# A change to a kernel

A Trainium2 kernel in raw Bass for eight cores. Each change is traced through the code before it is run; then its result is given, and at the end why.

## The inputs

From the reference program:

~~~python
kernel_name = 'mk_macaron_d2_jaxref_r8_9ea596'
~~~

The reference program's inputs, by name, type and shape, before any split over the cores:

~~~text
L0_attn_x: float32 [32, 256, 128]
L0_attn_w_qkv: float32 [384, 128]
L0_attn_w_proj: float32 [128, 128]
L0_attn_b_proj: float32 [128]
L0_ffn_W_r: float32 [128, 128]
L0_ffn_W_k: float32 [128, 128]
L0_ffn_W_v: float32 [128, 128]
L0_ffn_mu_r: float32 [128]
L0_ffn_mu_k: float32 [128]
L1_attn_W_qkv: float32 [128, 3072]
L1_attn_b_qkv: float32 [3072]
L1_attn_W_out: float32 [1024, 128]
L1_attn_b_out: float32 [128]
L1_ffn_weight: float32 [128, 128]
L1_ffn_alpha: float32 [1]
L1_ffn_bias: float32 [128]
~~~

## The kernel

This version passes the check below. Parts that the changes do not touch are left out, as marked.

~~~python
from contextlib import ExitStack
import numpy as np
import concourse.bass as bass
import concourse.mybir as mybir
from concourse.bass_utils import run_bass_kernel_spmd
F32 = mybir.dt.float32
F32R = mybir.dt.float32r
ALU = mybir.AluOpType
ACT = mybir.ActivationFunctionType
AX_X = mybir.AxisListType.X
CORES = 8
BATCH, S, C = 32, 256, 128
NB = BATCH // CORES
P = 128
J = S // P
H, D = 16, 64
HD = H * D
PAIRS = H // 2
# ... lines 19 to 31 left out
NEVER = 1e6
DVE_PIECES = (0, 1, 4, 5)
NORM, UPDATE = "dve", "dve"
WARM_GAP, WARM_SHARE = 0.3, 0.6
# ... lines 36 to 41 stand in the diff
    if value > 0:
        eng.wait_ge(sem, value)
class Pair:
    def __init__(self, n):
        self.n = n
        self.b, self.pr = divmod(n, PAIRS)
        self.slot = n % 2
        self.at = n % SLOTS
# ... lines 50 to 54 left out
def macaron_kernel(nc, x_in, w_qkv0, w_proj0, b_proj0, W_r, W_k, W_v, mu_r, mu_k,
                   W_qkv1, b_qkv1, W_out1, b_out1, w_tern, alpha, bias_tern, pos_t, x_out):
    ctx = ExitStack()
    with ctx:
        def sb(name, shape, dt=F32):
            return ctx.enter_context(nc.sbuf_tensor(name, shape, dt))
        def sem(name):
            return ctx.enter_context(nc.semaphore(name))
        def sems(prefix, names):
            return {n: sem(f"{prefix}_{n}") for n in names.split()}
        x = sb("x", [P, NB, J, C])
        ident, ones = sb("ident", [P, P]), sb("ones", [P, P])
        stats = sb("stats", [P, NB, J, 6])
        moments = sb("moments", [P, NB, J, 2])
        var_eps, rstd = sb("var_eps", [P, NB, J]), sb("rstd", [P, NB, J])
        minus_half = sb("minus_half", [P, J])
        w_raw = sb("w_raw", [P, 8, P])
        FR, FK, FV, WQ, WK, WV, WP, TW = range(8)
        wT = sb("wT", [P, 8, P])
        wr_prev, wk_prev = sb("wr_prev", [P, P]), sb("wk_prev", [P, P])
        w_A = sb("w_A", [P, P])
        mu_rows = sb("mu_rows", [2, P])
        mu = sb("mu", [P, 4])
        bqkv_rows = sb("bqkv_rows", [3 * PAIRS, P])
# ... lines 79 to 85 stand in the diff
        work = sb("work", [P, NB, WORK])
        def tile(at, count):
            return work[:, :, at * S:(at + count) * S]
# ... lines 89 to 107 left out
        o_odd, odd_sum = sb("o_odd", [P, 2, J, C]), sb("odd_sum", [P, 2, J, C])
        w1_raw = sb("w1_raw", [P, 3 * HD])
        p1 = w1_raw[:, 0:4 * J * S].rearrange("p (s h c q) -> p s h c q", s=2, h=2, c=J)
        def bank(name, width=1):
            return ctx.enter_context(nc.psum_tensor(name, [P, 512 * width], F32))
        bank0, bank12, bank3, bank45, bank6, bank7 = (
            bank(name, width) for name, width in (("bank0", 1), ("bank12", 2), ("bank3", 1), ("bank45", 2),
                                                  ("bank6", 1), ("bank7", 1)))
        banks = [bank0, bank12[:, 0:512], bank12[:, 512:1024], bank3, bank45[:, 0:512], bank45[:, 512:1024],
                 bank6, bank7]
        def halves(b, w=C):
            return banks[b][:, 0:J * w].rearrange("p (j c) -> p j c", j=J)
        def two(ap):
            return ap.rearrange("p (j c) -> p j c", j=J)
# ... lines 122 to 130 left out
        x_flat = x[:, :, :, :].rearrange("p b j c -> p b (j c)")
        N_CONSTS = 4
        MU_BANK, FR_BANK, FKV_BANK, ATTN0_BANK, TERN_BANK, BQKV_BANK = 2, 6, 3, 3, 3, 3
# ... lines 134 to 172 left out
        def setup_pe(pe):
# ... lines 174 to 176 left out
            pe.transpose(banks[MU_BANK][:, 0:2], mu_rows[:, :], ident[0:2, 0:2]).then_inc(u["mu_ready"], 1)
            pe.transpose(banks[FR_BANK][:, 0:P], w_raw[:, FR, :], ident[:, :]).then_inc(u["ffn_wT_ready"], 1)
            for i, k in enumerate((FK, FV)):
                mm = pe.transpose(banks[FKV_BANK][:, i * P:(i + 1) * P], w_raw[:, k, :], ident[:, :])
            mm.then_inc(u["ffn_wT_ready"], 1)
        def setup_dve(dve):
            dve.wait_ge(u["mu_ready"], 1)
            dve.tensor_copy(mu[:, 0:2], banks[MU_BANK][:, 0:2]).then_inc(u["mu_ready"], 1)
            dve.tensor_scalar(mu[:, 2:4], banks[MU_BANK][:, 0:2], -1.0, 1.0, ALU.mult, ALU.add).then_inc(u["mu_ready"], 1)
            dve.wait_ge(u["mu_ready"], 3)
            dve.wait_ge(u["ffn_wT_ready"], 1)
            for out, share in ((wT[:, FR, :], mu[:, 0:1]), (wr_prev[:, :], mu[:, 2:3])):
                dve.tensor_scalar(out, banks[FR_BANK][:, 0:P], share, None, ALU.mult).then_inc(u["ffn_w_ready"], 1)
        def setup_act(act):
            act.wait_ge(u["mu_ready"], 3)
            act.wait_ge(u["ffn_wT_ready"], 2)
            for out, share in ((wT[:, FK, :], mu[:, 1:2]), (wk_prev[:, :], mu[:, 3:4])):
                act.activation(out, banks[FKV_BANK][:, 0:P], ACT.Copy, scale=share).then_inc(u["ffn_w_ready"], 1)
            act.activation(wT[:, FV, :], banks[FKV_BANK][:, P:2 * P], ACT.Copy, scale=0.25).then_inc(u["ffn_w_ready"], 1)
        N_FFN_W = 5
        def attn0_w_pe(pe):
            pe.wait_ge(u["attn0_w_loaded"], 16 * 2)
            pe.wait_ge(u["ffn_w_ready"], N_FFN_W)
            pe.matmul(banks[ATTN0_BANK][:, 0:P], w_raw[:, WQ, :], w_raw[:, WK, :], start=True, stop=True)
# ... lines 201 to 210 stand in the diff
        def attn0_w_act(act):
            at = banks[ATTN0_BANK]
            act.wait_ge(u["attn0_wT_ready"], 1)
            act.activation(w_A[:, :], at[:, 0:P], ACT.Copy, scale=ATTN0_SCALE).then_inc(u["attn0_w_ready"], 1)
            act.copy(wT[:, WV:WP + 1, :].rearrange("p k c -> p (k c)"), at[:, P:3 * P]).then_inc(u["attn0_w_ready"], 1)
        def tern_abs_dve(dve):
            dve.wait_ge(u["tern_w_loaded"], 16 * 2)
            dve.tensor_reduce(tern[:, 0:1], w_raw[:, TW, :], AX_X, ALU.add,
                              apply_absolute_value=True).then_inc(u["tern_abs"], 1)
        def tern_w_dve(dve):
            at = banks[TERN_BANK]
            count = [0]
            def chained(ins):
                count[0] += 1
# ... lines 225 to 238 stand in the diff
        PIECE = 512
        PIECES = 2 * HD // PIECE
        def w1_piece(i):
# ... lines 242 to 255 left out
        VO_BANK, HALF_PAIRS = 3, PAIRS // 2
        def vo_heads(i):
            half, par = divmod(i, 2)
            return slice(half * PAIRS + par, (half + 1) * PAIRS, 2)
        def vo_turn_pe(half):
            def run(pe):
# ... lines 262 to 266 left out
                for i in range(HALF_PAIRS):
                    at = 2 * HD + (half * HALF_PAIRS + i) * P
                    mm = pe.transpose(banks[VO_BANK][:, i * P:(i + 1) * P], w1_raw[:, at:at + P], ident[:, :])
# ... lines 270 to 310 left out
        def bqkv_act(act):
            act.wait_ge(u["bqkv_T_ready"], 1)
            act.copy(bqkv[:, :, :].rearrange("p z i -> p (z i)"),
                     banks[BQKV_BANK][:, 0:3 * PAIRS]).then_inc(u["bqk_ready"], 1)
        def bv_rows_pe(pe):
            pe.wait_ge(u["bqk_ready"], 1)
            for i in range(PAIRS):
                mm = pe.matmul(banks[BQKV_BANK][:, P:2 * P], bqkv[:, 2, i:i + 1].to_broadcast([P, P]), wout[:, i, :],
                               start=(i == 0), stop=(i == PAIRS - 1))
            mm.then_inc(u["bv_rows_ready"], 1)
        def bout_dve(dve):
            dve.wait_ge(u["bias_loaded"], 16 * 3)
            dve.wait_ge(u["bv_rows_ready"], 1)
            dve.tensor_tensor(bout_b[:, :], bout_b[:, :], banks[BQKV_BANK][:, P:2 * P],
                              ALU.add).then_inc(u["bout_ready"], 1)
        LN = "stats moments var_ready rstd xn_ready t_ready"
        LN_PLAN = (("dve", "stats", 0.57), ("dve", "moments", 0.34), ("pool", "deviation", 1.05),
                   (NORM, "normalise", 1.6 if NORM == "pool" else 0.72), ("pe", "turn", 0.22))
        BIAS_PLAN = (("pool", "bias", 0.74, SIDE),)
        def ln_stats(dve, q, s):
            for j in range(J):
                dve.bn_stats(stats[:, s, j, :], x[:, s, j, :]).then_inc(q["stats"], 1)
        def ln_moments(dve, q, s):
            for j in range(J):
                dve.wait_ge(q["stats"], J * s + j + 1)
                dve.bn_aggr(moments[:, s, j, :], stats[:, s, j, :]).then_inc(q["moments"], 1)
        def ln_deviation(pool, q, s):
            pool.wait_ge(q["moments"], J * (s + 1))
            pool.tensor_scalar(var_eps[:, s, :], moments[:, s, :, 1], EPS, None, ALU.add).then_inc(q["var_ready"], 1)
            pool.wait_ge(q["var_ready"], s + 1)
            pool.tensor_tensor(rstd[:, s, :], var_eps[:, s, :], minus_half[:, :], ALU.pow).then_inc(q["rstd"], 1)
        def ln_normalise(dve, q, s):
            dve.wait_ge(q["rstd"], s + 1)
            for j in range(J):
# ... lines 345 to 351 stand in the diff
            for j in range(J):
                pe.wait_ge(q["xn_ready"], J * s + j + 1)
                mm = pe.transpose(out[:, j, :], xn[:, s, j, :], ident[:, :])
            mm.then_inc(q["t_ready"], 1)
        CHAIN_BANKS = ([(0, 1)] * 5, [(4, 6)] * 5, [(7, 7)] * 5, [(5, 5)] * AWAY + [(7, 7)] * (5 - AWAY))
        def bank_a(s, at):
            return banks[CHAIN_BANKS[s][at][0]][:, 0:S]
        def bank_b(s, at):
            return banks[CHAIN_BANKS[s][at][1]][:, S:2 * S]
# ... lines 361 to 444 left out
        def attn0_layer(at, q, before):
# ... lines 446 to 450 left out
            def pe(eng, step, s):
                A, B = CHAIN_BANKS[s][at]
# ... lines 453 to 494 left out
            def act(eng, step, s):
                A, B = CHAIN_BANKS[s][at]
# ... lines 497 to 507 left out
                elif step == "exp":
                    eng.wait_ge(q["max_ready"], s + 1)
                    for j in range(J):
                        eng.activation(prob[:, s, j * S:(j + 1) * S], halves(B, S)[:, j, :], ACT.Exp,
                                       bias=nmax0[:, s, j:j + 1],
                                       accum_out=den0[:, s, j:j + 1]).then_inc(q["exp_ready"], 1)
                elif step == "turned probs":
                    eng.wait_ge(q["pT_ready"], s + 1)
                    eng.copy(probT[:, s, :], banks[A][:, :]).then_inc(q["pT_copied"], 1)
                elif step == "divide":
                    eng.wait_ge(q["den_ready"], s + 1)
                    eng.wait_ge(q["o_ready"], s + 1)
                    for j in range(J):
                        eng.activation(two(orow[:, s, :])[:, j], two(bank_b(s, at))[:, j], ACT.Copy,
                                       scale=rden0[:, s, j:j + 1]).then_inc(q["o_copied"], 1)
            def dve(eng, step, s):
                if step == "stats":
                    eng.wait_ge(before["updated"], s + 1)
# ... lines 526 to 537 left out
                elif step == "update":
                    eng.wait_ge(q["y_ready"], s + 1)
                    eng.wait_ge(q["bias_added"], s + 1)
                    eng.tensor_tensor(x_flat[:, s, :], x_flat[:, s, :], bank_b(s, at), ALU.add).then_inc(q["updated"], 1)
            def pool(eng, step, s):
                if step == "deviation":
                    ln_deviation(eng, q, s)
                elif step == "normalise":
                    ln_normalise(eng, q, s)
# ... lines 547 to 560 stand in the diff
                    eng.wait_ge(q["xT_ready"], s + 1)
                    for j in range(J):
                        mm = eng.matmul(two(bank_b(s, at))[:, j, :], xT[:, s, 1 + j * P:1 + (j + 1) * P], wT[:, TW, :],
                                        start=True, stop=True)
                    mm.then_inc(q["y_ready"], 1)
            def act(eng, step, s):
                eng.wait_ge(q["t_ready"], s + 1)
                eng.copy(xT[:, s, 1:1 + S], bank_a(s, at)).then_inc(q["xT_ready"], 1)
            def dve(eng, step, s):
                if step == "stats":
                    eng.wait_ge(before["updated"], s + 1)
# ... lines 572 to 591 stand in the diff
            PLAN = LN_PLAN + (("act", "high", 0.38), ("dve", "low", 0.48))
            def pe(eng, step, s):
                enter_banks(eng, s, at)
                turn_tokens(eng, q, s, two(bank_a(s, at)))
            def act(eng, step, s):
                eng.wait_ge(q["t_ready"], s + 1)
# ... lines 598 to 604 stand in the diff
                elif step == "normalise":
                    ln_normalise(eng, q, s)
                elif step == "low":
                    eng.wait_ge(q["x_hi_ready"], s + 1)
                    eng.tensor_tensor(x_lo[:, s, :], bank_a(s, at), x_hi[:, s, :].bitcast(F32),
# ... lines 610 to 618 left out
        a_b = sems("ab", LN + " bias_added xT_ready xA_ready v_ready xA_copied v_copied s_ready "
                              "max_ready exp_ready pT_ready pT_copied den_ready o_ready o_copied y_ready updated")
        t_d = sems("td", LN + " bias_added xT_ready y_ready updated")
        s_e = sems("se", LN + " x_hi_ready x_lo_ready")
        t_f = sems("tf", LN + " bias_added xT_ready y_ready updated")
        layer_sems = (f_a, a_b, f_c, t_d, s_e)
        layers = (ffn_layer(0, f_a, None), attn0_layer(1, a_b, f_a), ffn_layer(2, f_c, a_b), tern_layer(3, t_d, f_c),
# ... lines 626 to 632 stand in the diff
        def apart(t):
            return t.n >= APART_FROM
        def o_bank(t, par):
            return 7 if par and apart(t) else 6
# ... lines 637 to 648 stand in the diff
        def misc_use(t, place):
            for pr, at, what, part, back in MISC_USES:
                if (pr, at) == (t.pr, place) and in_misc(what, t.b - back):
                    return what, part, t.b - back
            return None
        def misc_before(t, place):
            at = [use[:2] for use in MISC_USES].index((t.pr, place)) + len(MISC_USES) * t.b
            for before in range(at - 1, -1, -1):
                b, k = divmod(before, len(MISC_USES))
                _, _, what, part, back = MISC_USES[k]
# ... lines 659 to 674 stand in the diff
        def has_part(engine, name, t):
            if name in ("misc 0", "misc 1"):
                use = misc_use(t, int(name[-1]))
# ... lines 678 to 689 stand in the diff
                return t.exists and not on_dve(t, 1)
            return t.exists
# ... lines 692 to 698 stand in the diff
                return MISC_US[misc_use(t, int(name[-1]))[0]]
            return PART_US["act", "misc"] if engine == "act" else PART_US["dve", "tern"]
        def done(engine, name, n):
            return part_end.get((engine, name, n), NEVER) + HOPS[engine] if n >= 0 else 0.0
        def odd_done(n):
            return done(*(("dve", "odd") if n >= 0 and on_dve(Pair(n), 1) else ("act", "divide odd")), n)
        def misc_done(engine, use):
            return misc_end.get((engine, *use), NEVER) + HOPS[engine]
        def misc_freed(t, place):
            before = misc_before(t, place)
# ... lines 709 to 740 stand in the diff
            if name == "project":
                return max(loaded, done("dve", "sums", n - 1), done("dve", "rest of queries", n - 1),
                           ended.get((SPLITS, PIECES - 1), NEVER) + HOPS["dve"])
            if name == "sums":
                return max(done("act", "split queries", n), done("pool", "rest of keys", n - 2),
# ... lines 746 to 770 left out
            if name == "weigh even":
                free_at = done("dve", "even", n - 1) if n > APART_FROM else odd_done(n - 1)
                return max(done("act", "exp", n), free_at, ended.get((VO, VO_GROUPS), NEVER),
                           misc_done("act", ("values", J * (t.pr // PG) + J - 1, b)))
            if name == "weigh odd":
                free_at = odd_done(n - 1) if apart(t) else done("dve", "even", n)
                if n == APART_FROM:
                    free_at = max(free_at, *(ended.get((s, END), NEVER) + HOPS["dve"] for s in range(NB)))
# ... lines 779 to 784 stand in the diff
                b_2, pr_2 = divmod(n - b - 2, PAIRS - 1)
                return max(done("dve", "odd", n), done("pool", "add odd", b_2 * PAIRS + pr_2))
            return done("act", "divide odd", n)
        ATTN0_W, TERN_W, SPLITS, BIASES, ZEROS, VO = range(NB, NB + 6)
        PARTS = [("pe", "maxima", "turn maxima"), ("pe", "weigh even", "weigh odd"),
                 ("pe", "misc 0", "misc 1"), ("pe", "scores"), ("pe", "project"),
# ... lines 791 to 797 stand in the diff
        CHAINS = LOOP + len(PARTS)
        chain_plan = [[(at, *planned) for at, layer in enumerate(layers) for planned in layer["plan"][s]] for s in range(NB)]
# ... lines 800 to 806 stand in the diff
            ("dve", w1_lo(i), 0.75, SIDE) if i in DVE_PIECES else ("pool", w1_lo(i), 1.3, SIDE))])
        chain_plan.append([(0, *planned) for planned in (
            ("pe", bqkv_pe, 0.1), ("act", bqkv_act, 0.2), ("pe", bv_rows_pe, 1.8), ("dve", bout_dve, 0.3))])
# ... lines 810 to 813 left out
                ("pe", vo_pe(i), 1.2), ("act", vo_hi_act(i), 0.59), ("dve", vo_lo_dve(i), 0.72))])
        for engine, *names in PARTS:
            chain_plan.append([(n, engine, name, part_us(engine, name, Pair(n))) for n in range(LAST_STEP + 1)
# ... lines 817 to 823 stand in the diff
        place, last = [0] * CHAINS, [None] * CHAINS
        ready = [*STARTS, *LOADED] + [0.0] * len(PARTS)
        ended, part_end, misc_end, pe_us = {}, {}, {}, []
        def passed(s, layer, step):
            return (layer, step) not in {planned[::2][:2] for planned in chain_plan[s][place[s]:]}
        def could_begin(s):
# ... lines 830 to 836 left out
            if (s, layer, step) == (0, 0, "keys"):
                begin = max(begin, FIRST_WEIGHTS)
            for chain, at in after.get((s, layer, step), ()):
                begin = max(begin, ended.get((chain, at), NEVER) + HOPS["dve"])
# ... lines 841 to 847 stand in the diff
            return s >= LOOP and chain_plan[s][place[s]][1:3] in (("pe", "maxima"), ("pe", "scores"))
        def order(s):
            layer, engine, step = chain_plan[s][place[s]][:3]
# ... lines 851 to 880 left out
        at, seen = 0.0, False
        for k, (begin, s, layer, step) in enumerate(chain_steps["pe"]):
# ... lines 883 to 900 left out
                    step(eng)
        def o_head(t, par):
# ... lines 903 to 909 stand in the diff
            def project(t):
                if t.pr == 0:
# ... lines 912 to 914 left out
                wait(eng, q["k_sum_ready"], t.n)
                wait(eng, q["q_lo_ready"], t.n)
                cols = slice(t.pr * P, (t.pr + 1) * P)
                for z in range(2):
# ... lines 919 to 921 left out
                    mm = eng.matmul(out, wqk_lo[:, z, cols], x_hi[:, t.b, :], start=False, stop=True)
                mm.then_inc(q["qk_ready"], 1)
            def row_max(t):
# ... lines 925 to 929 left out
                wait(eng, q["mT_copied"], t.n)
                for j in range(J):
                    for par, r in enumerate(HALF):
                        mm = eng.matmul(halves(MAX_BANK[par], S)[:, j, :], q_hi[r, t.at, j * P:(j + 1) * P],
                                        k_hi[r, t.at, :], start=True, stop=True)
                        if j == J - 1:
                            mm.then_inc(q["max_scored"], 1)
            def turn_maxima(t):
                eng.wait_ge(q["max_ready"], t.n + 1)
                eng.transpose(banks[MAX_BANK[0]][0:2 * J, 0:P], nm1[:, t.slot, :], ident[:, :]).then_inc(q["mT_ready"], 1)
            def scores(t):
                if t.n == 0:
                    eng.wait_ge(s_e["x_lo_ready"], 2)
                    eng.wait_ge(layer_sems[AWAY - 1]["updated"], NB)
# ... lines 944 to 948 left out
                for c in range(J):
# ... lines 950 to 952 left out
                    for i, (k_part, q_part) in enumerate(terms):
                        for par, r in enumerate(HALF):
                            mm = eng.matmul(halves(S_BANK[par], S)[:, c, :], k_part[r], q_part[r], start=(i == 0),
                                            stop=(i == len(terms) - 1))
                            if c == J - 1 and i == len(terms) - 1:
                                mm.then_inc(q["scores_ready"], 1)
            def weigh(t, par):
# ... lines 960 to 963 left out
                if par == 0 and t.pr % PG == 0:
                    eng.wait_ge(q["v_copied"], t.b * VG + J * (t.pr // PG + 1))
                if apart(t):
                    if t.n == APART_FROM and par == 1:
                        eng.wait_ge(s_e["x_lo_ready"], NB)
                    wait_o_read(eng, t.back(1), par if t.n > APART_FROM else 1)
# ... lines 970 to 973 left out
                for j in range(J):
                    for c in range(J):
                        mm = eng.matmul(o_head(t, par)[:, j, :], p1[:, t.slot, par, c, j * P:(j + 1) * P],
                                        v1[:, c, 2 * t.pr + par, :], start=(c == 0), stop=(c == J - 1))
                mm.then_inc(q["pv_ready"], 1)
            def misc(t, place):
                what, part, b = misc_use(t, place)
                before = misc_before(t, place)
# ... lines 982 to 984 left out
                else:
                    last, last_part, last_b = before
                    if last == "values":
                        eng.wait_ge(q["v_copied"], last_b * VG + last_part + 1)
# ... lines 989 to 995 stand in the diff
                    g, j = divmod(part, J)
                    heads = slice(g * HG, (g + 1) * HG)
                    toks = slice(j * P, (j + 1) * P)
                    out = banks[MISC][:, :]
# ... lines 1000 to 1002 left out
                    eng.matmul(out, lo, wvo_hi[:, heads, :].rearrange("p h c -> p (h c)"), start=False, stop=True).then_inc(q["v_ready"], 1)
                elif what == "tern turn":
# ... lines 1005 to 1011 stand in the diff
                        mm = eng.matmul(halves(MISC)[:, j, :], xT[:, b, 1 + j * P:1 + (j + 1) * P], wT[:, TW, :],
                                        start=True, stop=True)
                    mm.then_inc(t_f["y_ready"], 1)
            def part(name, t):
                if name == "maxima":
# ... lines 1017 to 1030 left out
        def attn1_act(eng):
            def exp(t):
                eng.wait_ge(q["scores_ready"], 2 * (t.n + 1))
                wait(eng, q["pv_ready"], 2 * (t.n - 1))
                eng.activation(p1[:, t.slot, :, :, :].rearrange("p h c q -> p (h c q)"), bank45[:, :], ACT.Exp,
                               scale=ATTN1_SCALE).then_inc(q["exp_ready"], 1)
            def misc(t, place):
                what, part, b = misc_use(t, place)
                if what == "values":
                    g, j = divmod(part, J)
                    eng.wait_ge(q["v_ready"], b * VG + part + 1)
# ... lines 1042 to 1044 left out
                else:
                    eng.wait_ge(t_f["t_ready"], b + 1)
                    eng.copy(xT[:, b, 1:1 + S], banks[MISC][:, 0:S]).then_inc(t_f["xT_ready"], 1)
            def divide_odd(t):
                eng.wait_ge(q["rden_ready"], 2 * (t.n + 1))
                k = t.n - t.b
                wait(eng, q["odd_added"], k - 1)
                for j in range(J):
                    eng.activation(o_odd[:, k % 2, j, :], o_head(t, 1)[:, j, 0:C], ACT.Copy,
                                   scale=rden1[:, t.slot, 1, j:j + 1]).then_inc(q["odd_divided"], 1)
            def part(name, t):
                if name == "turned maxima":
                    eng.wait_ge(q["mT_ready"], t.n + 1)
                    wait(eng, m_placed[t.slot], 32 * (t.n // 2))
                    eng.copy(m_rows[:, t.slot, :], banks[MAX_BANK[0]][0:2 * J, 0:P]).then_inc(q["mT_copied"], 1)
# ... lines 1060 to 1065 left out
                elif name == "split keys":
                    eng.wait_ge(q["k_sum_ready"], t.n + 1)
                    wait(eng, q["scores_ready"], 2 * (t.n - SLOTS + 1))
                    eng.copy(k_hi[:, t.at, :], k_sum[:, t.slot, :]).then_inc(q["k_hi_ready"], 1)
                elif name == "split queries":
# ... lines 1071 to 1073 left out
                    wait(eng, q["scores_ready"], 2 * (t.n - SLOTS + 1))
                    eng.activation(q_hi[:, t.at, :], halves(QK_BANK, S)[:, 0, :], ACT.Identity,
                                   bias=bqk[:, 0, t.pr:t.pr + 1]).then_inc(q["q_hi_ready"], 1)
# ... lines 1077 to 1082 stand in the diff
                eng.reciprocal(rden1[:, t.slot, par, :], o_head(t, par)[:, :, C]).then_inc(q["rden_ready"], 1)
# ... lines 1084 to 1110 stand in the diff
                elif name == "rest of queries":
                    eng.wait_ge(q["q_hi_ready"], t.n + 1)
                    eng.scalar_tensor_tensor(out=q_lo[:, t.at, :], in0=halves(QK_BANK, S)[:, 0, :],
# ... lines 1114 to 1120 stand in the diff
                    eng.wait_ge(q["q_hi_ready"], t.n + 1)
                    wait(eng, q["k_lo_ready"], t.n - 1)
                    wait(eng, q["k_hi_ready"], t.n - 1)
                    eng.scalar_tensor_tensor(out=k_sum[:, t.slot, :], in0=halves(QK_BANK, S)[:, 1, :],
                                             scalar=bqk[:, 1, t.pr:t.pr + 1], in1=pos[:, :], op0=ALU.add,
                                             op1=ALU.add).then_inc(q["k_sum_ready"], 1)
                elif name in ("even", "odd"):
# ... lines 1128 to 1135 stand in the diff
            wait(eng, q["scores_ready"], 2 * (t.n - SLOTS + 1))
            eng.tensor_tensor(k_lo[:, t.at, :], k_sum[:, t.slot, :], k_hi[:, t.at, :].bitcast(F32),
                              ALU.subtract).then_inc(q["k_lo_ready"], 1)
        def attn1_pool(eng):
            def part(name, t):
# ... lines 1141 to 1144 left out
                    rest_of_keys(eng, t)
                elif name == "add odd":
                    k = t.n - t.b
# ... lines 1148 to 1154 stand in the diff
                                      odd_sum[:, t.b % 2] if t.pr else bout_b[:, :].unsqueeze(1).to_broadcast([P, J, C]),
                                      ALU.add).then_inc(q["odd_added"], 1)
                elif name == "deviation":
# ... lines 1158 to 1165 stand in the diff
                if name == "place maxima":
                    eng.wait_ge(q["mT_copied"], t.n + 1)
                    wait(eng, q["scores_ready"], 2 * (t.n - 1))
                    if t.n == 0:
                        eng.wait_ge(u["max_at_ready"], 3)
                    for par, row in enumerate((0, D)):
                        eng.dma_start(max_row[row:row + 1, t.slot, :].bitcast(F32).rearrange("o (j p) -> o j p", j=J),
# ... lines 1173 to 1180 stand in the diff
        @block.sync
        def _(sp):
            setup_sync(sp)
            run_chains(sp, "sp", attn1_sync(sp))
            sp.wait_ge(stored, 16 * NB)
# ... lines 1186 to 1226 left out
~~~

## The check

Each version is built for the chip and then run in the instruction-level simulator with its race detector on. The run must end, and the outputs must be finite and agree with the reference within bounds. A version can fail by a data race, a semaphore race, a deadlock, NaN or inf, wrong values, a read of memory that it has not written, or a refusal by the build. The simulator fills memory that was never written with NaN and refuses most reads of bytes that still belong to an earlier tile. The race detector takes semaphore waits and drains, with what follows from them, as order. Queue order serves between TensorE's matmuls and transposes, except in the row-tile case below; on another engine it does not order a compute instruction's write after an earlier compute instruction's read, whatever the distance. It also counts as data races, when nothing orders them, two engines on one PSUM bank and 32-partition quadrant, reads included; two matmuls from different row tiles of one tiling mode into one bank and quadrant; and two Pool instructions in which different Q7 cores both read or both write the same 16 partitions, the cores being counted from each operand's start partition. A wait on an engine's compute instruction covers its earlier compute instructions. Most reads of SBUF or PSUM bytes last written under another tensor's name are refused, padding included.

## Change 1, to the kernel above

~~~diff
--- before.py
+++ after.py
@@ -36,6 +36,7 @@
 AWAY = 2
 SIDE = True
 SLOTS = 4
+STAGES = (0.0, 0.0, 0.0, 0.0, 0.0, 0.0, 3.0, 3.0, 3.0, 3.0, 5.0, 5.0, 5.0, 6.0, 6.0, 6.0, 6.0, 6.0)
 SWITCH, STICK = 0.14, 0.5
 APART_FROM = 14
 def wait(eng, sem, value):
@@ -79,7 +80,7 @@
         bproj_b, bout_b, btern_b = sb("bproj_b", [P, C]), sb("bout_b", [P, C]), sb("btern_b", [P, C])
         alpha_b = sb("alpha_b", [P, 1])
         tern = sb("tern", [P, 4])
-        tern_neg = sb("tern_neg", [P, P])
+        tern_neg, tern_w = sb("tern_neg", [P, P]), sb("tern_w", [P, P])
         xn = sb("xn", [P, NB, J, C])
         xT = sb("xT", [P, NB, 1 + S])
         WORK = 8 * S
@@ -201,10 +202,8 @@
             for i, k in enumerate((WV, WP)):
                 mm = pe.transpose(banks[ATTN0_BANK][:, (i + 1) * P:(i + 2) * P], w_raw[:, k, :], ident[:, :])
             mm.then_inc(u["attn0_wT_ready"], 1)
-        def tern_w_pe(pe):
+        def tern_sum_pe(pe):
             pe.wait_ge(u["attn0_w_ready"], 2)
-            pe.wait_ge(u["tern_w_loaded"], 16 * 2)
-            pe.transpose(banks[TERN_BANK][:, 0:P], w_raw[:, TW, :], ident[:, :]).then_inc(u["tern_wT_ready"], 1)
             pe.wait_ge(u["tern_abs"], 1)
             pe.matmul(banks[TERN_BANK][:, P:P + 1], ones[:, :], tern[:, 0:1], start=True, stop=True
                       ).then_inc(u["tern_sum"], 1)
@@ -225,14 +224,20 @@
                 ins.then_inc(u["tern_chain"], 1)
                 dve.wait_ge(u["tern_chain"], count[0])
             dve.wait_ge(u["tern_sum"], 1)
-            dve.wait_ge(u["tern_wT_ready"], 1)
             chained(dve.tensor_scalar(tern[:, 1:2], at[:, P:P + 1], 1.0 / (C * C), 0.7, ALU.mult, ALU.mult))
             chained(dve.tensor_scalar(tern[:, 2:3], tern[:, 1:2], -1.0, None, ALU.mult))
-            chained(dve.tensor_scalar(tern_neg[:, :], at[:, 0:P], tern[:, 2:3], None, ALU.is_lt))
-            chained(dve.scalar_tensor_tensor(out=wT[:, TW, :], in0=at[:, 0:P], scalar=tern[:, 1:2],
+            chained(dve.tensor_scalar(tern_neg[:, :], w_raw[:, TW, :], tern[:, 2:3], None, ALU.is_lt))
+            chained(dve.scalar_tensor_tensor(out=tern_w[:, :], in0=w_raw[:, TW, :], scalar=tern[:, 1:2],
                                              in1=tern_neg[:, :], op0=ALU.is_gt, op1=ALU.subtract))
-            dve.tensor_scalar(wT[:, TW, :], wT[:, TW, :], alpha_b[:, 0:1], 0.5, ALU.mult,
-                              ALU.mult).then_inc(u["tern_w_ready"], 1)
+            chained(dve.tensor_reduce(tern[:, 3:4], tern_w[:, :], AX_X, ALU.add))
+            chained(dve.tensor_scalar(tern[:, 2:3], tern[:, 3:4], -1.0 / C, None, ALU.mult))
+            chained(dve.tensor_scalar(tern_w[:, :], tern_w[:, :], tern[:, 2:3], alpha_b[:, 0:1], ALU.add, ALU.mult))
+        def tern_turn_pe(pe):
+            pe.wait_ge(u["tern_chain"], 7)
+            pe.transpose(banks[TERN_BANK][:, 0:P], tern_w[:, :], ident[:, :]).then_inc(u["tern_wT_ready"], 1)
+        def tern_turned_act(act):
+            act.wait_ge(u["tern_wT_ready"], 1)
+            act.activation(wT[:, TW, :], banks[TERN_BANK][:, 0:P], ACT.Copy, scale=0.5).then_inc(u["tern_w_ready"], 1)
         def late_setup_pool(pool):
             pool.wait_ge(u["bias_loaded"], 16 * 3)
             pool.tensor_scalar(btern_b[:, :], btern_b[:, :], 0.5, None, ALU.mult).then_inc(u["btern_ready"], 1)
@@ -345,7 +350,6 @@
                 dve.tensor_scalar(xn[:, s, j, :], x[:, s, j, :], moments[:, s, j, 0:1], rstd[:, s, j:j + 1],
                                   ALU.subtract, ALU.mult).then_inc(q["xn_ready"], 1)
         def add_bias(pool, q, s, row):
-            pool.wait_ge(q["xn_ready"], J * (s + 1))
             pool.tensor_tensor(x[:, s], x[:, s], row[:, :].unsqueeze(1).to_broadcast([P, J, C]),
                                ALU.add).then_inc(q["bias_added"], 1)
         def turn_tokens(pe, q, s, out):
@@ -547,14 +551,29 @@
                 elif step == "bias":
                     if s == 0:
                         eng.wait_ge(u["bias_loaded"], 16 * 3)
+                    eng.wait_ge(q["xn_ready"], J * (s + 1))
                     add_bias(eng, q, s, bproj_b)
             return dict(plan=[PLAN] * NB, pe=pe, act=act, dve=dve, pool=pool)
+        def turn_x(pe, s, out):
+            for j in range(J):
+                mm = pe.transpose(out[:, j, :], x[:, s, j, :], ident[:, :])
+            return mm
+        def tern_update(dve, q, s, y):
+            dve.wait_ge(q["y_ready"], s + 1)
+            dve.wait_ge(q["rstd"], s + 1)
+            dve.wait_ge(q["bias_added"], s + 1)
+            for j in range(J):
+                dve.scalar_tensor_tensor(out=x[:, s, j, :], in0=y[:, j, :], scalar=rstd[:, s, j:j + 1],
+                                         in1=x[:, s, j, :], op0=ALU.mult, op1=ALU.add).then_inc(q["updated"], 1)
         def tern_layer(at, q, before):
-            PLAN = LN_PLAN + BIAS_PLAN + (("act", "turned", 0.38), ("pe", "project", 0.45), ("dve", "update", 0.42))
+            PLAN = (("pe", "turn", 0.22, SIDE), ("dve", "stats", 0.57), ("act", "turned", 0.38, SIDE),
+                    ("pool", "bias", 0.74, SIDE), ("dve", "moments", 0.34), ("pe", "project", 0.45, SIDE),
+                    ("pool", "deviation", 1.05), ("dve", "update", 0.7))
             def pe(eng, step, s):
                 if step == "turn":
                     enter_banks(eng, s, at)
-                    turn_tokens(eng, q, s, two(bank_a(s, at)))
+                    eng.wait_ge(before["updated"], s + 1)
+                    turn_x(eng, s, two(bank_a(s, at))).then_inc(q["t_ready"], 1)
                 elif step == "project":
                     if s == 0:
                         eng.wait_ge(u["tern_w_ready"], 1)
@@ -572,20 +591,16 @@
                     ln_stats(eng, q, s)
                 elif step == "moments":
                     ln_moments(eng, q, s)
-                elif step == "normalise":
-                    ln_normalise(eng, q, s)
                 elif step == "update":
-                    eng.wait_ge(q["y_ready"], s + 1)
-                    eng.wait_ge(q["bias_added"], s + 1)
-                    eng.tensor_tensor(x_flat[:, s, :], x_flat[:, s, :], bank_b(s, at), ALU.add).then_inc(q["updated"], 1)
+                    tern_update(eng, q, s, two(bank_b(s, at)))
             def pool(eng, step, s):
                 if step == "deviation":
                     ln_deviation(eng, q, s)
-                elif step == "normalise":
-                    ln_normalise(eng, q, s)
                 elif step == "bias":
                     if s == 0:
                         eng.wait_ge(u["btern_ready"], 1)
+                    eng.wait_ge(q["t_ready"], s + 1)
+                    eng.wait_ge(q["stats"], J * (s + 1))
                     add_bias(eng, q, s, btern_b)
             return dict(plan=[PLAN] * NB, pe=pe, act=act, dve=dve, pool=pool)
         def split_layer(at, q, before):
@@ -598,7 +613,7 @@
                 eng.copy(x_hi[:, s, :], bank_a(s, at)).then_inc(q["x_hi_ready"], 1)
             def dve(eng, step, s):
                 if step == "stats":
-                    eng.wait_ge(before["updated"], s + 1)
+                    eng.wait_ge(before["updated"], J * (s + 1))
                     ln_stats(eng, q, s)
                 elif step == "moments":
                     ln_moments(eng, q, s)
@@ -626,7 +641,7 @@
                   split_layer(4, s_e, t_d))
         q = sems("b", "qk_ready q_hi_ready q_lo_ready k_sum_ready k_hi_ready k_lo_ready v_ready v_copied "
                       "max_scored max_ready mT_ready mT_copied scores_ready exp_ready pv_ready rden_ready x_added "
-                      "odd_divided odd_added updated")
+                      "odd_divided odd_added")
         m_placed = [sem(f"b_m_placed{i}") for i in range(2)]
         stored = sem("x_stored")
         QK_BANK, MAX_BANK, MISC, S_BANK = 0, (1, 2), 3, (4, 5)
@@ -637,12 +652,12 @@
         def on_dve(t, par):
             return par == 0 or t.pr == PAIRS - 1
         def added(n):
-            return J * (n + 1 + (n + 1) // PAIRS)
+            return J * (n + 1) + (J + 1) * ((n + 1) // PAIRS)
         HALF = (slice(0, D), slice(D, P))
         VG = J * G
-        MISC_USES = [(0, 0, "tern turn", 0, 2), (0, 1, "values", 7, 1), (1, 0, "tern project", 0, 2)] + [
-            (1 + k, 1, "values", k, 0) for k in range(7)]
-        FINISH_AT, NORMALISE_AT = 6, 7
+        MISC_USES = [(0, 1, "values", 7, 1)] + [(1 + k, 1, "values", k, 0) for k in range(5)] + [
+            (6, 0, "tern turn", 0, 1), (6, 1, "values", 5, 0), (7, 0, "tern project", 0, 1), (7, 1, "values", 6, 0)]
+        FINISH_AT = 6
         def in_misc(what, b):
             return 0 <= b < NB
         LAST_STEP = (NB + 1) * PAIRS + 3
@@ -659,16 +674,15 @@
                 if in_misc(what, b - back):
                     return what, part, b - back
             return None
-        STAGE = {"project": 0, "sums": 0, "split keys": 0, "split queries": 0, "rest of keys": 0,
-                 "rest of queries": 0, "maxima": 3, "turn maxima": 3,
-                 "turned maxima": 3, "place maxima": 3, "scores": 5, "exp": 5,
-                 "weigh even": 5, "weigh odd": 6, "even": 6, "odd": 6, "divide odd": 6, "add odd": 6}
+        STAGE = dict(zip(("project", "sums", "split keys", "split queries", "rest of keys", "rest of queries",
+                          "maxima", "turn maxima", "turned maxima", "place maxima", "scores", "exp",
+                          "weigh even", "weigh odd", "even", "odd", "divide odd", "add odd"), STAGES))
         PART_US = {("pe", "maxima"): 0.25, ("pe", "weigh"): 0.9, ("pe", "scores"): 0.97, ("pe", "project"): 0.71,
                    ("pe", "turn"): 0.11,
                    ("act", "exp"): 1.0, ("act", "turned"): 0.27, ("act", "split"): 0.38, ("act", "misc"): 0.59,
                    ("dve", "rest"): 0.48, ("dve", "maxima"): 1.22, ("dve", "even"): 0.9, ("dve", "odd"): 0.15,
-                   ("act", "divide"): 0.6, ("pool", "add"): 0.75, ("dve", "finish"): 1.3, ("dve", "sums"): 0.48,
-                   ("dve", "normalise"): 0.72, ("dve", "tern"): 0.42,
+                   ("act", "divide"): 0.6, ("pool", "add"): 0.75, ("dve", "finish"): 0.91, ("dve", "sums"): 0.48,
+                   ("dve", "tern"): 0.7,
                    ("pool", "rest"): 0.75, ("pool", "deviation"): 1.05, ("pool", "bias"): 0.75, ("sp", "place"): 0.9,
                    ("sp", "store"): 0.5}
         MISC_US = {"values": 0.71, "tern turn": 0.25, "tern project": 0.45}
@@ -678,12 +692,8 @@
                 if engine == "dve":
                     return bool(use) and use[0] == "tern project"
                 return bool(use) and (engine == "pe" or use[0] != "tern project")
-            if name in ("finish", "deviation"):
+            if name in ("finish", "deviation", "bias"):
                 return t.pr == FINISH_AT and 0 <= t.b - 1 < NB
-            if name == "normalise":
-                return t.pr == NORMALISE_AT and 0 <= t.b - 1 < NB
-            if name == "bias":
-                return bool(misc_use(t, 0)) and misc_use(t, 0)[0] == "tern turn"
             if name == "store":
                 return bool(misc_use(t, 0)) and misc_use(t, 0)[0] == "tern project"
             if name in ("divide odd", "add odd"):
@@ -692,7 +702,7 @@
         HOPS = dict(zip(("pe", "act", "dve", "pool", "sp"), HOPS_IN))
         def part_us(engine, name, t):
             if name == "odd" and on_dve(t, 1):
-                return PART_US["dve", "even"]
+                return PART_US["dve", "even"] + 0.44
             if name[:4] != "misc":
                 return PART_US[engine, name.split()[0]]
             if engine == "pe":
@@ -709,32 +719,32 @@
             if before is None:
                 return ended.get((VO, VO_GROUPS), NEVER) + HOPS["dve"]
             return misc_done("dve" if before[0] == "tern project" else "act", before)
+        def b_at(b):
+            return (b + 1) * PAIRS + FINISH_AT
         def misc_ready(engine, t, place):
             what, part, b = misc_use(t, place)
             if engine == "act" and what == "values" and b > 0:
                 return max(misc_done("pe", (what, part, b)), done("pe", "weigh odd", (b - 1) * PAIRS + (part // J + 1) * PG - 1))
             if engine == "dve":
-                return max(misc_done("pe", (what, part, b)), done("pool", "bias", t.n - 1))
+                return max(misc_done("pe", (what, part, b)), done("pool", "bias", b_at(b)), done("pool", "deviation", b_at(b)))
             if engine != "pe":
                 return misc_done("pe", (what, part, b))
             free_at = misc_freed(t, place)
             if what == "values":
                 return max(free_at, ended.get((b, END), NEVER) + HOPS["dve"])
             if what == "tern turn":
-                return max(free_at, done("dve", "normalise", (b + 1) * PAIRS + NORMALISE_AT))
+                return max(free_at, done("dve", "odd", (b + 1) * PAIRS - 1))
             return max(free_at, misc_done("act", ("tern turn", 0, b)))
         def part_ready(engine, name, t):
             n, b = t.n, t.b
             if name in ("misc 0", "misc 1"):
                 return misc_ready(engine, t, int(name[-1]))
             if name == "finish":
-                return max(done("dve", "odd", b * PAIRS - 1), done("pool", "add odd", b * PAIRS - 2))
+                return done("dve", "odd", b * PAIRS - 1)
             if name == "deviation":
                 return done("dve", "finish", n)
-            if name == "normalise":
-                return done("pool", "deviation", n - NORMALISE_AT + FINISH_AT)
             if name == "bias":
-                return done("dve", "normalise", (b - 1) * PAIRS + NORMALISE_AT)
+                return max(done("dve", "finish", n), misc_done("pe", ("tern turn", 0, b - 1)))
             if name == "store":
                 return done("dve", "misc 0", n)
             loaded = ended.get((b, END), NEVER) + HOPS["dve"]
@@ -779,6 +789,8 @@
                 return max(done("act", "exp", n), free_at)
             if name == "even":
                 return done("pe", "weigh even", n)
+            if name == "odd" and on_dve(t, 1):
+                return max(done("pe", "weigh odd", n), done("pool", "add odd", n - 1))
             if name == "odd":
                 return done("pe", "weigh odd", n)
             if name == "divide odd":
@@ -791,7 +803,7 @@
                  ("act", "misc 0", "misc 1"), ("act", "divide odd"), ("act", "exp"), ("act", "turned maxima"),
                  ("act", "split queries"), ("act", "split keys"),
                  ("dve", "rest of queries"), ("dve", "maxima"), ("dve", "even", "odd"),
-                 ("dve", "misc 0", "finish", "normalise"), ("dve", "sums"),
+                 ("dve", "misc 0", "finish"), ("dve", "sums"),
                  ("pool", "rest of keys"), ("pool", "add odd"), ("pool", "bias", "deviation"),
                  ("sp", "place maxima"), ("sp", "store")]
         LOOP = NB + 6
@@ -800,7 +812,8 @@
         chain_plan.append([(0, *planned) for planned in (
             ("pe", attn0_w_pe, 0.45), ("act", attn0_w_act, 0.66))])
         chain_plan.append([(0, *planned) for planned in (
-            ("dve", tern_abs_dve, 0.2), ("pe", tern_w_pe, 0.25), ("dve", tern_w_dve, 1.7),
+            ("dve", tern_abs_dve, 0.3), ("pe", tern_sum_pe, 0.11), ("dve", tern_w_dve, 2.0),
+            ("pe", tern_turn_pe, 0.11), ("act", tern_turned_act, 0.3),
             ("pool", late_setup_pool, 0.6))])
         chain_plan.append([(i, *planned) for i in range(PIECES) for planned in (
             ("act", w1_hi_act(i), 0.59),
@@ -817,7 +830,7 @@
                                for name in names if has_part(engine, name, Pair(n))])
         END = len(layers) - 1
         after = {(0, 1, "queries"): [(ATTN0_W, 0)], (0, 3, "project"): [(TERN_W, 0)],
-                 (0, 3, "bias"): [(TERN_W, 0)], (TERN_W, 0, tern_w_pe): [(ATTN0_W, 0)],
+                 (0, 3, "bias"): [(TERN_W, 0)], (TERN_W, 0, tern_sum_pe): [(ATTN0_W, 0)],
                  (BIASES, 0, bqkv_pe): [(TERN_W, 0)], (VO, 0, chain_plan[VO][0][2]): [(BIASES, 0)], (3, AWAY, "turn"): [(2, END)]}
         chain_steps = {name: [] for name in ("pe", "act", "dve", "pool", "sp")}
         free = dict.fromkeys(chain_steps, 0.0)
@@ -841,7 +854,7 @@
             return begin
         IN_STEP = dict(pe=("turn maxima", "maxima", "scores", "weigh odd", "misc 0", "project", "misc 1", "weigh even"),
                        act=("misc 0", "split queries", "turned maxima", "exp", "divide odd", "split keys", "misc 1"),
-                       dve=("sums", "rest of queries", "maxima", "even", "odd", "misc 0", "finish", "normalise"),
+                       dve=("sums", "rest of queries", "maxima", "even", "odd", "misc 0", "finish"),
                        pool=("rest of keys", "add odd", "bias", "deviation"), sp=("place maxima", "store"))
         in_rows = [False]
         def rows(s):
@@ -903,7 +916,7 @@
             return banks[o_bank(t, par)][:, 0:J * VW].rearrange("p (j w) -> p j w", j=J)
         def wait_o_read(eng, t, par):
             if par == 0 or t.pr == PAIRS - 1:
-                wait(eng, q["x_added"], added(t.n - 1) + J * (par + 1) if t.n >= 0 else 0)
+                wait(eng, q["x_added"], (added(t.n) if par else added(t.n - 1) + J) if t.n >= 0 else 0)
             else:
                 wait(eng, q["odd_divided"], J * (t.n - t.b) + J if t.n >= 0 else 0)
         def attn1_pe(eng):
@@ -989,7 +1002,7 @@
                     elif last == "tern turn":
                         eng.wait_ge(t_f["xT_ready"], last_b + 1)
                     elif last == "tern project":
-                        eng.wait_ge(t_f["updated"], last_b + 1)
+                        eng.wait_ge(t_f["updated"], J * (last_b + 1))
                 if what == "values":
                     if part == 0:
                         eng.wait_ge(s_e["x_lo_ready"], b + 1)
@@ -1005,7 +1018,10 @@
                     if b == NB - 1:
                         for _ in range(KEEP_WARM):
                             eng.transpose(banks[S_BANK[0]][:, 0:P], ident[:, :], ident[:, :])
-                    turn_tokens(eng, t_f, b, halves(MISC))
+                    for j in range(J):
+                        eng.wait_ge(q["x_added"], added((b + 1) * PAIRS - 1) - (J - 1 - j))
+                        mm = eng.transpose(halves(MISC)[:, j, :], x[:, b, j, :], ident[:, :])
+                    mm.then_inc(t_f["t_ready"], 1)
                 else:
                     eng.wait_ge(t_f["xT_ready"], b + 1)
                     for j in range(J):
@@ -1077,6 +1093,12 @@
             return part
         def attn1_dve(eng):
             def divide(t, par):
+                start = added(t.n - 1) + J * par
+                if par and on_dve(t, par):
+                    eng.wait_ge(q["odd_added"], (PAIRS - 1) * (t.b + 1))
+                    eng.wait_ge(q["x_added"], start)
+                    eng.tensor_tensor(x[:, t.b], x[:, t.b], odd_sum[:, t.b % 2], ALU.add).then_inc(q["x_added"], 1)
+                    start += 1
                 eng.wait_ge(q["pv_ready"], 2 * t.n + par + 1)
                 if par:
                     wait(eng, q["odd_divided"], J * (t.n - t.b - 1))
@@ -1084,27 +1106,21 @@
                 if not on_dve(t, par):
                     return
                 eng.wait_ge(q["rden_ready"], 2 * t.n + par + 1)
-                wait(eng, q["x_added"], added(t.n - 1) + J * par)
+                wait(eng, q["x_added"], start)
                 for j in range(J):
                     eng.scalar_tensor_tensor(out=x[:, t.b, j, :], in0=o_head(t, par)[:, j, 0:C],
                                              scalar=rden1[:, t.slot, par, j:j + 1], in1=x[:, t.b, j, :],
                                              op0=ALU.mult, op1=ALU.add).then_inc(q["x_added"], 1)
             def finish(b):
-                eng.wait_ge(q["odd_added"], (PAIRS - 1) * (b + 1))
-                eng.wait_ge(q["x_added"], added((b + 1) * PAIRS - 1))
-                eng.tensor_tensor(x[:, b], x[:, b], odd_sum[:, b % 2], ALU.add).then_inc(q["updated"], 1)
-                eng.wait_ge(q["updated"], b + 1)
-                ln_stats(eng, t_f, b)
+                for j in range(J):
+                    eng.wait_ge(q["x_added"], added((b + 1) * PAIRS - 1) - (J - 1 - j))
+                    eng.bn_stats(stats[:, b, j, :], x[:, b, j, :]).then_inc(t_f["stats"], 1)
                 ln_moments(eng, t_f, b)
             def reduce(t):
                 eng.wait_ge(q["max_scored"], 2 * (t.n + 1))
                 wait(eng, q["mT_ready"], t.n - 1)
                 eng.tensor_reduce(nm1[:, t.slot, :], bank12[:, :].rearrange("p (i k) -> p i k", k=S), AX_X, ALU.max,
                                   negate=True).then_inc(q["max_ready"], 1)
-            def tern_update(b):
-                eng.wait_ge(t_f["y_ready"], b + 1)
-                eng.wait_ge(t_f["bias_added"], b + 1)
-                eng.tensor_tensor(x[:, b], x[:, b], halves(MISC), ALU.add).then_inc(t_f["updated"], 1)
             def part(name, t):
                 if name == "maxima":
                     reduce(t)
@@ -1114,7 +1130,7 @@
                                              scalar=bqk[:, 0, t.pr:t.pr + 1], in1=q_hi[:, t.at, :].bitcast(F32),
                                              op0=ALU.add, op1=ALU.subtract).then_inc(q["q_lo_ready"], 1)
                 elif name == "misc 0":
-                    tern_update(t.b - 2)
+                    tern_update(eng, t_f, t.b - 1, halves(MISC))
                 elif name == "sums":
                     if t.n == 0:
                         eng.wait_ge(u["attn1_b_loaded"], 16 * 4)
@@ -1128,8 +1144,6 @@
                     divide(t, int(name == "odd"))
                 elif name == "finish":
                     finish(t.b - 1)
-                elif name == "normalise":
-                    ln_normalise(eng, t_f, t.b - 1)
             return part
         def rest_of_keys(eng, t):
             eng.wait_ge(q["k_hi_ready"], t.n + 1)
@@ -1148,7 +1162,7 @@
                     eng.wait_ge(q["odd_divided"], J * (k + 1))
                     if t.pr == 0:
                         eng.wait_ge(u["bout_ready"], 1)
-                        wait(eng, q["updated"], t.b - 1)
+                        wait(eng, q["x_added"], added((t.b - 1) * PAIRS - 1) if t.b > 1 else 0)
                     else:
                         eng.wait_ge(q["odd_added"], k)
                     eng.tensor_tensor(odd_sum[:, t.b % 2], o_odd[:, k % 2],
@@ -1158,8 +1172,10 @@
                     ln_deviation(eng, t_f, t.b - 1)
                     eng.wait_ge(t_f["rstd"], t.b)
                 elif name == "bias":
-                    add_bias(eng, t_f, t.b - 2, btern_b)
-                    eng.wait_ge(t_f["bias_added"], t.b - 1)
+                    eng.wait_ge(t_f["t_ready"], t.b)
+                    eng.wait_ge(t_f["stats"], J * t.b)
+                    add_bias(eng, t_f, t.b - 1, btern_b)
+                    eng.wait_ge(t_f["bias_added"], t.b)
             return part
         def attn1_sync(eng):
             def part(name, t):
@@ -1173,8 +1189,8 @@
                                       m_rows[par * J:(par + 1) * J, t.slot, :].bitcast(F32)
                                       ).then_inc(m_placed[t.slot], 16)
                 elif name == "store":
-                    b = t.b - 2
-                    eng.wait_ge(t_f["updated"], b + 1)
+                    b = t.b - 1
+                    eng.wait_ge(t_f["updated"], J * (b + 1))
                     eng.dma_start(xout_v[:, b, :], x_flat[:, b, :]).then_inc(stored, 16)
             return part
         block = ctx.enter_context(nc.Block())
~~~

### Trace

1. Hunks in order.
- `STAGES` tuple, 18 floats.
- New SBUF `tern_w` [P, P].
- `tern_w_pe` becomes `tern_sum_pe`. The ternary weight is built untransposed on DVE, turned by `tern_turn_pe` in bank 3 and copied by `tern_turned_act` into `wT[:, TW]`. Semaphores: `tern_chain`, `tern_wT_ready`, `tern_w_ready`.
- `add_bias` loses its `xn_ready` wait; attention layer 0 takes it over.
- `turn_x` and `tern_update` are new. The tern layer no longer normalises. `updated` there counts J per batch, and the split layer waits accordingly.
- `q["updated"]` is dropped and `added` is changed.
- `MISC_USES` is rearranged, with tern turn at pair 6 and project at pair 7, back 1.
- Planner entries, `after`, `IN_STEP` and `wait_o_read` change.
- `misc` waits, `divide`, `finish`, odd_sum reuse, bias and store change.

2. Algebra of the weight. Rows of `w_raw[:, TW, :]` are outputs, and the free dim is inputs. The DVE forms (w > t) - (w < -t), sums over inputs into `tern[:, 3:4]`, scales by -1/C into `tern[:, 2:3]`, then computes (w + (-mean)) * alpha. x @ centredᵀ equals (x - mean(x)) @ wᵀ, and `tern_update` multiplies by rstd per token. The 0.5 is applied on ACT. The bias is added to x outside the rstd product. The value matches the former `xn @ wT`.

3. Count of `tern_chain`: scalar, scalar, is_lt, scalar_tensor_tensor, reduce, scalar, scalar = 7. `pe.wait_ge(u["tern_chain"], 7)` agrees. `tern[:, 2:3]` is rewritten at 6 after its reader at 3; `chained` waits after each, so the write follows the read. The two pointer scalars in op 7 are both F32. `tern_w` is first written at op 4 before any read. `alpha_b` was read in the same place under the same load waits.

4. Bank 3 in setup. The sum matmul waits `attn0_w_ready` 2 (ACT's reads done). DVE reads column P at op 1. The turn writes after chain 7, so after that read. ACT reads after `tern_wT_ready`. Does the next writer, `bqkv_pe`, wait for ACT? Its body is left out. `after` puts BIASES behind TERN_W, and `tern_w_ready` now comes from the last bank reader, as it formerly came after it. Nothing printed shows a hole.

5. Tern layer, x accesses. PE turn waits `before["updated"]` s+1 and reads x. DVE stats waits the same. Pool bias waits `t_ready` s+1 and `stats` J*(s+1), then writes x. DVE update waits `y_ready`, `rstd` and `bias_added`. Every write of x follows every earlier read. xT: ACT overwrites after the turn, which follows the prior layer's update. rstd[:, s]: the split layer's Pool write follows split moments, behind `before["updated"], J * (s + 1)`, so behind the DVE read of rstd. In `updated`, s=0 gives 2 and s=3 gives 8; the split wait for s=3 is 8.

6. Deadlock inside the chain? Plan order is turn, stats, turned, bias, moments, project, deviation, update. Each wait names an earlier entry. For s=2 and 3 both halves are in bank 7: project waits `xT_ready`, so ACT has left the bank. Update reads after `y_ready`. The next turn in that bank waits for `xn_ready` behind `updated`. `enter_banks` and the planner's handling of SIDE are left out.

7. `x_added` by hand, J=2. Pairs 0 to 6 add 2 each: 14. Pair 7 even: 16. The odd_sum add: 17. The two odd pieces: 18 and 19. `added(7)` = 16 + 3 = 19. In `divide`, start = added(6)+2 = 16, then 17 after the add; both waits close. Next batch: added(8) = 18+3 = 21, which is 19+2. End of batch 3: 64+12 = 76 = 4*19. `wait_o_read` for pair 7 par 1 uses added(7)=19, and par 0 uses 14+2=16. Right.

8. odd_sum. The DVE add at pair 7 waits `odd_added` 7*(b+1), for b=0 the add of pair 6 (k=6, count 7). Could DVE then block the producer? Pool add odd(6) needs ACT divide odd(6), which needs DVE odd(6), already issued. The planner makes "odd" of pair 7 wait for `done("pool","add odd",n-1)`. Slot reuse: at t.b=2, Pool waits `added(7)`=19, past the reader's 17. At t.b=3 it waits added(15)=38; the slot-1 reader is at 36. Closed.

9. Turn and finish in the loop. PE waits 19-1=18 for j=0 and 19 for j=1, exactly the two last products. DVE `finish` uses the same counts. All increments come from DVE, in queue order; the Trainium skill says its queue is strict FIFO. Pool bias for batch t.b-1 waits `t_ready` t.b and `stats` J*t.b, then deviation. `b_at(0)`=14 is where both parts sit. Update is at n=15 and store at n=15 with `updated` 2. The last ones are n=38 and n=39, within LAST_STEP 43.

10. MISC bank order. Values 0 to 4 are at pairs 1 to 5, turn at (6,0), values 5 at (6,1), project at (7,0), values 6 at (7,1), and values 7 at the next pair 0. Values 5 waits `xT_ready` before overwriting bank 3. Project waits `v_copied` for part 5. Values 6 waits `updated` J*(last_b+1). The Trainium skill makes two engines on one bank and quadrant a collision, and each handover here has a wait. For t.b=0 the tern uses are skipped as out of range. For t.b=4 the turn's predecessor resolves to values 7 of batch 3, and project's to the turn.

11. Do values arrive in time? `weigh even` of pair 6 stands at row 8b+11 and values 7 at 8b+8; pair 4 at 8b+9 and values 5 at 8b+6. Overwriting v1: part 6 is at 8b+7, after weigh odd of the previous pair 7 at 8b+5. Closed.

12. KEEP_WARM writes bank 4 at n=38, before the x_added wait. ACT's last read there is exp(31). PE's `weigh` of pair 31 waits for exp, and the turn is planned only after "odd" 31, so it is behind that weigh in the queue. TensorE takes queue order, so the write is ordered.

13. STAGES: six 0, four 3, three 5, five 6 against the 18 names in order reproduces the old mapping. They are now floats; the code that uses them is left out.

14. Operands: `tern_update` has one PSUM input, one SBUF input and a pointer scalar, all starting at partition 0. The fp32 transpose of x matches its fp32 bank output. `tern_w` adds 512 B per partition; the total cannot be formed.

15. Weighing: no fault is found. The riskiest new access is Pool's bias write into x while PE and DVE still read it, closed by the waits on `t_ready` and `stats`. Next is the odd_sum slot, closed by the `x_added` wait. What remains open lies in unprinted parts (`bqkv_pe`, `enter_banks`, planner order). The forecast is a pass.

Verdict before the run: it passes the check (chance of passing: 82 in 100).

### Result

The version passed the check.

## Why change 1 passed

A near version failed with a data race:

~~~text
PsumBankConflict: PSUM bank conflict (core 0): PE WRITE(bank6) and the earlier DVE READ(bank6) both use PSUM bank 6, partitions 0-31, and nothing orders them: the earlier instruction is DVE instruction #246 and engine PE is only synchronized with DVE instructions through #245.
[cut]
~~~

From that version to this one:

~~~diff
--- before.py
+++ after.py
@@ -917,5 +917,5 @@
         def wait_o_read(eng, t, par):
             if par == 0 or t.pr == PAIRS - 1:
-                wait(eng, q["x_added"], added(t.n - 1) + J * (par + 1) if t.n >= 0 else 0)
+                wait(eng, q["x_added"], (added(t.n) if par else added(t.n - 1) + J) if t.n >= 0 else 0)
             else:
                 wait(eng, q["odd_divided"], J * (t.n - t.b) + J if t.n >= 0 else 0)
~~~

The change puts one extra `x_added` increment into pair 7's odd division, the `odd_sum` addition. The weak place is therefore every wait that used a fixed count for that pair. For batch 0, pair 6 ends at 14, pair 7 even at 16, the addition at 17, and the two odd products, which read the PSUM output, at 18 and 19.

The near version waits `added(t.n - 1) + J * (par + 1)`, which is 14 + 4 = 18 for par 1. That covers only the first odd product. The second still reads `o_head(t, par)[:, j, 0:C]` for j=1, and bank 6 holds that output wherever `apart(t)` is false. PE's next weigh then writes bank 6. The message says exactly this: a DVE read is #246, and PE is synchronized only through #245. It does not name the lines, but the one differing line makes j=1's product the likely #246.

The passing line uses `added(t.n)` = 19 for par 1 and `added(t.n - 1) + J` = 16 for par 0, so the last reader is covered. The deciding rule is in the message and on the PSUM skill page: two engines on one bank and quadrant need an order. The page calls an actual overlap a hardware collision.

The trace in hindsight. The forecast was right. Step 7 decided it: it recounts 14, 16, 17, 18, 19 and checks `wait_o_read` at 19 and 16. Step 15 ranked Pool's bias write and the `odd_sum` slot as riskiest and left this wait out, though the near failure lies here. Step 9 holds: every `x_added` increment comes from a DVE compute instruction, its queue is in order, and a wait on an engine's compute instruction covers its earlier compute instructions, so 18 and 19 stand for the two odd products. Steps 4, 6, 12, 13 and 15 leaned on left-out lines (`bqkv_pe`, `enter_banks`, planner order); the pass settles those doubts for the simulator only.

To carry over. When a change adds an increment in the middle of a counted group, recompute every wait on that semaphore, and check that the target reaches the last instruction that still reads the bank about to be rewritten.
